# A change to a kernel

A Trainium2 kernel in raw Bass. Each change is traced through the code before it is run; then its result is given, and at the end why.

## The inputs

From the reference program:

~~~python
kernel_name = 'mk_gnn_resnorm_d4_gnn_r64_3ea19b'
~~~

The reference program's inputs, by name, type and shape:

~~~text
x: float32 [100000, 64]
src: int32 [50000]
dst: int32 [50000]
edge_attr_16: float32 [50000, 16]
L0_gnn_W: float32 [64, 64]
L0_gnn_c: float32 [1]
L1_gnn_W1_1: float32 [64, 64]
L1_gnn_W2_1: float32 [64, 64]
L1_gnn_W1_2: float32 [64, 64]
L1_gnn_W2_2: float32 [64, 64]
L2_gnn_W: float32 [64, 256]
L2_gnn_att_src: float32 [1, 4, 64]
L2_gnn_att_dst: float32 [1, 4, 64]
L2_gnn_bias: float32 [64]
L3_gnn_W: float32 [64, 64]
L3_gnn_a: float32 [144, 1]
~~~

## The kernel

This version passes the check below. Parts that the changes do not touch are left out, as marked.

~~~python
import itertools
import math
from contextlib import ExitStack
import concourse.bass as bass
from concourse import mybir
F32 = mybir.dt.float32
I32 = mybir.dt.int32
BF16 = mybir.dt.bfloat16
F16 = mybir.dt.float16
ALU = mybir.AluOpType
ACT = mybir.ActivationFunctionType
AX = mybir.AxisListType
P = 128
D = 64
HEADS = 4
N = 100000
E = 50000
GROUP = 8
NODES = P * GROUP
CH = -(-N // NODES)
# ... lines 21 to 23 left out
EDGES = P * JT
EC = -(-E // EDGES)
# ... lines 26 to 37 left out
RUN_STEPS = " ".join(f"run{j} head{(j - 1) % J}" for j in range(J))
LEVELS = 16
COLS = (1 << LEVELS) // P
# ... lines 41 to 47 stand in the diff
        self.n = i * unroll + r
        self.slot = r % unroll
        self.k = i + r // unroll
# ... lines 51 to 62 left out
class Engine:
    def __init__(self, sem, names):
        self.sem, self.names, self.next = sem, names.split(), 0
    def done(self, instruction, name):
        assert self.names[self.next % len(self.names)] == name, (name, self.names[self.next % len(self.names)])
        self.next += 1
# ... lines 69 to 74 stand in the diff
    def __call__(self, name):
        s = self.nc.alloc_semaphore(name)
# ... lines 77 to 86 left out
def lay_out_edges(nc, g, words, sem):
    ctx = ExitStack()
# ... lines 89 to 94 stand in the diff
        scat = [sb(f"lay_scat{s}", [P, T]) for s in range(ORDERS)]
        ends, at, at_f = sb("lay_ends", [1, 2]), sb("lay_at", [P, 1], I32), sb("lay_at_f", [P, 1])
        fix = [sb(f"lay_fix{s}", [P, 6]) for s in range(ORDERS)]
        diag = [sb(f"lay_diag{s}", [P, P]) for s in range(ORDERS)]
        link = [sb(f"lay_link{s}", [P, P]) for s in range(ORDERS)]
# ... lines 100 to 105 stand in the diff
            @block.gpsimd
            def _(gp):
                gp.iota(at[:, :], pattern=[[1, 1]], base=-1, channel_multiplier=T).then_inc(const, 1)
                gp.memset(ends[:, :], -1.0).then_inc(const, 1)
            @block.sync
            def _(sp):
                sp.wait_ge(const, 2)
                for s in range(ORDERS):
# ... lines 114 to 120 stand in the diff
                        sp.dma_start(key[s][q][:, :], g.keys[s][q:q + EP, :].rearrange("(p t) a -> p (t a)", p=P)).then_inc(loaded[s], 16)
                    sp.dma_start(other[s][:, :], g.others[s][:, :].rearrange("(p t) a -> p (t a)", p=P)).then_inc(loaded[s], 16)
                    sp.dma_start(g.contrib[s][:, :], g.contribs[s][:, :].rearrange("(p t) a -> p (t a)", p=P)).then_inc(loaded[s], 16)
            @block.vector
# ... lines 125 to 130 stand in the diff
                    before, now, after = key[s]
                    first, last = now[:, 0:1], now[:, T - 1:T]
# ... lines 133 to 150 left out
                    dve[s].done(v.tensor_tensor(on, whole, more[s][:, T - 1:T], ALU.mult), "c0")
# ... lines 152 to 183 left out
def set_up(nc, g, w, sem):
    ctx = ExitStack()
    with ctx:
        def sb(label, shape, dt=F32):
            return ctx.enter_context(nc.sbuf_tensor(f"su_{label}", shape, dt))
        ones = sb("ones", [D, P])
        w0 = sb("w0", [P, D])
        w_att = sb("w_att", [P, HEADS, D])
        att = sb("att", [P, 2, HEADS, D])
        prod = sb("prod", [P, 2, HEADS, D])
        summed = sb("summed", [P, 2, HEADS])
# ... lines 195 to 200 left out
        sum0 = sb("sum0", [P, 2])
# ... lines 202 to 205 left out
        const, loaded, pe_done, dve, pooled = (sem(f"su_{x}") for x in (
            "const", "loaded", "pe", "dve", "pooled"))
        with nc.Block() as block:
            @block.gpsimd
            def _(gp):
                gp.memset(g.ident[:, :], 0.0)
                gp.memset(g.zeros_bf[:, :], 0.0)
# ... lines 213 to 219 stand in the diff
                gp.memset(g.w1_pair[:, :, :], 0.0)
                gp.memset(g.w12_pair[:, :, :], 0.0)
                gp.memset(g.w00_pair[:, :, :], 0.0)
                gp.memset(g.ones[:, :], 1.0).then_inc(const, 1)
                gp.wait_ge(const, 1)
                gp.affine_select(out=g.ident[:, :], in_=g.ident[:, :], compare_op=ALU.not_equal, fill=1.0,
                                 base=0, pattern=[[-1, P]], channel_multiplier=1)
                gp.affine_select(out=g.earlier[:, :], in_=g.ones[:, :], compare_op=ALU.is_gt, fill=0.0,
                                 base=0, pattern=[[-1, P]], channel_multiplier=1).then_inc(const, 1)
# ... lines 229 to 231 left out
            def _(sp):
# ... lines 233 to 237 left out
                for a in range(2):
                    half = slice(a * D, (a + 1) * D)
# ... lines 240 to 261 left out
            def _(v):
# ... lines 263 to 269 left out
                v.wait_ge(const, 2)
                v.wait_ge(pe_done, 1)
                v.tensor_copy(g.k_row[:, :], colsum[:, :])
                step(v.tensor_copy(prod0[:, 1, :], w0[:, :]))
                step(v.tensor_tensor(prod0[:, 0, :], w0[:, :], g.k_row[:, :], ALU.mult))
# ... lines 275 to 284 stand in the diff
                step(v.tensor_scalar(g.k_cols[:, 0:1], g.k_cols[:, 0:1], EPS, None, ALU.mult))
                step(v.tensor_scalar(g.k_cols[:, 1:2], g.k_cols[:, 1:2], EPS * EPS, None, ALU.mult))
                step(v.tensor_tensor(prod[:, :, :, :].rearrange("p a h d -> p a (h d)"), att[:, :, :, :].rearrange("p a h d -> p a (h d)"),
# ... lines 288 to 301 left out
                for a in range(2):
                    half = slice(a * D, (a + 1) * D)
# ... lines 304 to 316 left out
def factors(nc, g, sem):
    ctx = ExitStack()
    with ctx:
        node, c = g.node, g.cs
# ... lines 321 to 330 stand in the diff
            @block.vector
# ... lines 332 to 436 left out
def place(nc, g, x, sem):
    ctx = ExitStack()
    with ctx:
        def sb(label, shape, dt=F32):
            return ctx.enter_context(nc.sbuf_tensor(f"pl_{label}", shape, dt))
        xin, row, x1 = sb("x", [P, 4, GROUP, D]), sb("row", [P, 4, GROUP, D + 4]), sb("x1", [P, 4, GROUP, D + 1])
        centred, squares, small = sb("centred", [P, 4, GROUP, D]), sb("squares", [P, 2, GROUP, D]), sb("small", [P, 4, 4, GROUP])
# ... lines 444 to 446 left out
        tailed, squared, rooted, scaled = (Engine(sem(f"pl_{q}"), q) for q in ("tails", "squares", "root", "x1"))
# ... lines 448 to 451 left out
        with nc.Block() as block:
# ... lines 453 to 458 left out
                            sp.wait_ge(shifted.sem, shifted.after(c0.n - 4, "centre"))
# ... lines 460 to 466 left out
                        sp.wait_ge(shifted.sem, shifted.after(c2.n, "shift"))
                        sp.nop(nofuse=True)
                        sp.wait_ge(tailed.sem, tailed.after(c2.n, "tails"))
# ... lines 470 to 487 left out
                        a.wait_ge(shifted.sem, shifted.after(n, "centre"))
# ... lines 489 to 500 left out
            def _(v):
                v.memset(x1[:, :, :, D:], 1.0).then_inc(ones, 1)
                def body(c0, c1, c2, c3):
# ... lines 504 to 507 left out
                        shifted.done(v.tensor_tensor(row[:, h, :, 0:D], xin[:, h, :, :], per_node("shift", n).to_broadcast([P, GROUP, D]), ALU.add), "shift")
                        if not (isinstance(n, int) and n < 4):
                            v.wait_ge(scaled.sem, scaled.after(n - 4, "x1"))
                        shifted.done(v.tensor_tensor(centred[:, h, :, :], xin[:, h, :, :], per_node("centre", n).to_broadcast([P, GROUP, D]), ALU.add), "centre")
                    if c2:
                        n, h, b = c2.n, c2.slot, c2.slot % 2
                        v.wait_ge(squared.sem, squared.after(n, "squares"))
# ... lines 515 to 519 left out
                    if c3:
                        n, h = c3.n, c3.slot
                        v.wait_ge(rooted.sem, rooted.after(n, "root"))
                        v.wait_ge(x1_stored[h], c3.k * 16)
# ... lines 524 to 529 stand in the diff
        self.turns, turned = {}, False
        for n, (level, m) in enumerate(self.steps):
            if (m >= IN_COLS) != turned:
                turned = not turned
                self.turns[n] = len(self.turns)
    def starts(self, n):
# ... lines 536 to 548 stand in the diff
    whole = ExitStack()
    with whole:
        words = whole.enter_context(nc.sbuf_tensor("sort_words", [P, ORDERS, 3, COLS], F32))
        ctx = ExitStack()
        with ctx:
            def sb(name, shape, dt=F32):
                return ctx.enter_context(nc.sbuf_tensor(name, shape, dt))
            def ps(name, shape):
                return ctx.enter_context(nc.psum_tensor(name, shape, F32))
            spare = sb("sort_spare", [P, ORDERS, 3, COLS // 2])
# ... lines 559 to 562 left out
            number = sb("sort_number", [P, COLS], I32)
            gray = sb("sort_gray", [P, COLS], I32)
            bit = sb("sort_bit", [P, COLS], I32)
# ... lines 566 to 575 stand in the diff
            flipped = [Engine(sem(f"sort_flipped{s}"), "flip") for s in range(ORDERS)]
            signs = Engine(sem("sort_signs"), "bit sign")
# ... lines 578 to 585 stand in the diff
                elif net.starts(n):
# ... lines 587 to 594 stand in the diff
                def _(sp):
                    sp.wait_ge(const, 1)
                    for s, key in enumerate((src, dst)):
                        sp.dma_start(keys[:, s, 0:ROW_E], key[0:P * ROW_E].rearrange("(p t) -> p t", t=ROW_E)).then_inc(loaded, 16)
                        sp.dma_start(keys[0:LAST_E, s, ROW_E:], key[P * ROW_E:E].rearrange("(p t) -> p t", t=1)).then_inc(loaded, 16)
# ... lines 600 to 604 left out
                    def body(c0):
# ... lines 606 to 612 stand in the diff
                                             .rearrange("(p j) k -> p (j k)", j=GROUP)).then_inc(x_loaded[h], 16)
                            else:
                                sp.dma_start(flat(xin[:, h, :, :]), chunk_rows(x, c0.n, D)).then_inc(x_loaded[h], 16)
                    stages(sp, CH, 4, 0, body, tail=1)
# ... lines 617 to 629 stand in the diff
                    def step(instruction):
                        nonlocal n
                        n += 1
                        instruction.then_inc(made, 1)
# ... lines 634 to 646 left out
                    def flip(s, n):
                        if not net.starts(n):
                            return
                        i = steps[n][0] - 1
                        if s == 0:
                            if i:
                                v.wait_ge(flipped[1].sem, flipped[1].after(i - 1, "flip"))
                            signs.done(v.tensor_scalar(bit[:, :], (gray if i else number)[:, :], max(i, 1), 1,
                                                       ALU.arith_shift_right, ALU.bitwise_and), "bit")
                            v.wait_ge(signs.sem, signs.after(i, "bit"))
                            signs.done(v.tensor_scalar(sign[:, :], bit[:, :], -2.0, 1.0, ALU.mult, ALU.add), "sign")
                            v.wait_ge(signs.sem, signs.after(i, "sign"))
                        if n:
                            v.wait_ge(compared[s].sem, compared[s].after(n - 1, "high"))
                        flipped[s].done(v.tensor_tensor(words[:, s, 0, :], words[:, s, 0, :], sign[:, :], ALU.mult), "flip")
                    def compare(s, n):
                        inputs_of(v, s, n)
                        low, high = net.halves(words[:, s, 0:1, :], n)
                        compared[s].done(v.tensor_tensor(net.kept(swap[:, s:s + 1, :], n)[:, 0], low[:, 0], high[:, 0], ALU.is_gt), "swap")
# ... lines 666 to 668 left out
                    def low(s, n):
                        low, high = net.halves(words[:, s, :, :], n)
                        v.wait_ge(copied[s].sem, copied[s].after(n, "spare"))
                        v.wait_ge(compared[s].sem, compared[s].after(n, "swap"))
                        compared[s].done(v.copy_predicated(low, every_word(s, n), high), "low")
                    def high(s, n):
# ... lines 675 to 706 stand in the diff
                        n = turn_step[k]
                        for s in range(ORDERS):
                            if net.starts(n):
                                t.wait_ge(flipped[s].sem, flipped[s].after(steps[n][0] - 1, "flip"))
                            t.wait_ge(compared[s].sem, compared[s].after(n - 1, "high"))
                            if s:
                                t.wait_ge(landed[0].sem, landed[0].after(k, "contrib"))
                            elif k:
                                t.wait_ge(landed[1].sem, landed[1].after(k - 1, "contrib"))
                            for w, name in enumerate(("key", "other", "contrib")):
# ... lines 717 to 779 stand in the diff
    H = HEADS if kind == "heads" else 1
    WOWN = D + 8
    LANDED = 16 * J
    WOTHER = {"heads": D + 8, "edge": D + 2}[kind]
# ... lines 784 to 788 left out
    ctx = ExitStack()
    with ctx:
        def sb(label, shape, dt=F32):
            return ctx.enter_context(nc.sbuf_tensor(f"{name}_{label}", shape, dt))
        def ps(label, shape):
            return ctx.enter_context(nc.psum_tensor(f"{name}_{label}", shape, F32))
# ... lines 795 to 798 left out
        other = sb("other", [P, RING, J, WOTHER])
# ... lines 800 to 856 left out
        summed = f"run{J - 1}" if kind == "edge" else f"run{J - 1}_{H - 1}"
        FIX = Chunk(0, NCH, RING)
        with nc.Block() as block:
# ... lines 860 to 953 left out
            def _(v):
# ... lines 955 to 1034 left out
                    sums_dve.done(v.tensor_tensor(weights_t[:, 0:count], state[:, h, 0:count, WACC], logs[:, b, 0, 0:count], ALU.mult), "w0")
# ... lines 1036 to 1044 left out
                def y_rows(c, count, b2):
                    n, b = c.n, c.slot % 2
                    v.wait_ge(end_pe.sem, end_pe.after(n, "back"))
                    if begun(c, 2):
                        v.wait_ge(x3_made.sem, x3_made.after(n - 2))
                    y_made.done(v.tensor_tensor(y[:, b, 0:count, :], back[:, 0:count, :], b2, ALU.add))
# ... lines 1051 to 1089 left out
                        dve.done(v.tensor_tensor(tmp[:, 0, :, 0], ot[:, :, 1], g.own_d[:, bass.ds(n * J, J), 0], ALU.add), "s1")
# ... lines 1091 to 1141 left out
                def running_sums(c):
# ... lines 1143 to 1163 left out
                    for j in range(J):
# ... lines 1165 to 1167 left out
                        for q in range(H):
# ... lines 1169 to 1171 left out
                            run = v.scalar_tensor_tensor(out=state[:, h, j, part], in0=before[:, part], scalar=ex[:, b, 0, j, q:q + 1],
# ... lines 1173 to 1241 left out
                fix_dve.done(v.tensor_tensor(rises[:, :, :], spread[:, :, :], g.pen_fix[s][:, :].unsqueeze(1).to_broadcast([P, H, P]), ALU.add), "high")
# ... lines 1243 to 1336 left out
                def turned_rows(c, count):
                    n = c.n
                    for i in range(4):
                        a.wait_ge(end_pe.sem, end_pe.after(n, f"z{i}"))
                        if not (isinstance(n, int) and n < 1):
                            a.wait_ge(end_pe.sem, end_pe.after(n - 1, "back"))
                        end_act.done(a.activation(z_t[:, 4 * i:4 * i + 4, :], z_turned[:, 4 * i:4 * i + 4, :], ACT.Copy), f"z{i}")
# ... lines 1344 to 1365 left out
                a.wait_ge(fix_pe.sem, fix_pe.after(0, "turned"))
# ... lines 1367 to 1380 left out
            def _(t):
# ... lines 1382 to 1407 left out
                def turn(c):
                    n = c.n
                    t.wait_ge(end_dve.sem, end_dve.after(n, "z"))
                    for i in range(4):
                        if not (isinstance(n, int) and n < 1):
                            t.wait_ge(end_act.sem, end_act.after(n - 1, f"z{i}"))
                        for r in range(4):
                            j, q = (4 * i + r) // 2, r % 2
                            last = t.transpose(z_turned[:, 4 * i + r, :], z[:, 0, j, q * P:(q + 1) * P], g.ident[:, :])
                        end_pe.done(last, f"z{i}")
# ... lines 1418 to 1437 left out
                t.wait_ge(fix_act.sem, fix_act.after(0, "turned"))
# ... lines 1439 to 1442 left out
                if kind == "heads":
                    c = FIX
                    turn(c)
                    convolved(c, 1)
# ... lines 1447 to 1459 stand in the diff
    return next(x.n + i for i, x in enumerate(c) if x)
def pair_rows(table, n, width):
    return table[bass.ds(n * 2 * NODES, 2 * NODES), :].rearrange("(q p j) k -> p q (j k)", q=2, p=P)
# ... lines 1463 to 1467 left out
def attend_edges0(nc, g, sem):
    name, s, RING, SKEW = "e0", 0, 4, 7
    W, COUNT, TOP, WSTATE = D + 4, D + 1, D + 2, D + 3
    NH2, S1, ZS, EZ = range(D, D + 4)
    ctx = ExitStack()
    with ctx:
        def sb(label, shape, dt=F32):
            return ctx.enter_context(nc.sbuf_tensor(f"{name}_{label}", shape, dt))
        def ps(label, shape):
            return ctx.enter_context(nc.psum_tensor(f"{name}_{label}", shape, F32))
        from_rows, to_rows = sb("from_rows", [P, RING, 2, J], I32), sb("to_rows", [P, RING, J], I32)
        first, same = sb("first", [P, RING, J], I32), sb("same", [P, RING, J])
        mine, other = sb("mine", [P, RING, J, W]), sb("other", [P, RING, J, W])
# ... lines 1481 to 1483 left out
        big, squares = sb("big", [P, 2, J, D]), sb("squares", [P, J, D])
# ... lines 1485 to 1491 left out
        att, low, exps, above, elu = (sb(q, [P, J, D]) for q in ("att", "low", "exps", "above", "elu"))
        z, z_squares, hp, y, y_squares = sb("z", [P, J, D]), sb("z_squares", [P, J, D]), sb("hp", [P, J, D]), sb("y", [P, 2, J, D]), sb("y_squares", [P, J, D])
        ball_t, small = sb("ball_t", [P, 11, J]), sb("small", [P, RING, 6, J])
        norm_t, row = sb("norm_t", [P, 2, 5, J]), sb("row", [P, RING, J, D + 1])
        turned = [ps(f"turned{i}", [P, 4, P]) for i in range(2)]
# ... lines 1497 to 1500 left out
        copied, turn, evac, product = (Step(sem(f"{name}_{q}"), 2) for q in ("copied", "turn", "evac", "product"))
# ... lines 1502 to 1508 left out
        centre = Engine(sem(f"{name}_centre"), "total centre spread var inverse")
# ... lines 1510 to 1611 left out
                    dve.done(v.tensor_tensor(big[:, 0, :, :], own_row_y[:, :, :], other_y[b][:, :, :], ALU.mult), "prod")
# ... lines 1613 to 1650 left out
                    dve.done(v.tensor_scalar(tmp[:, 14, :], tmp[:, 13, :], 1e-16, None, ALU.max), "low")
# ... lines 1652 to 1754 left out
                    ball.done(v.tensor_tensor(q[:, 8, :], q[:, 4, :], q[:, 6, :], ALU.mult), "s1")
# ... lines 1756 to 1781 left out
                    centre.done(v.scalar_tensor_tensor(out=rows, in0=per(q[:, 0, :], count), scalar=-1.0 / D, in1=rows, op0=ALU.mult, op1=ALU.add), "centre")
# ... lines 1783 to 1801 left out
                    v.wait_ge(centre.sem, centre.after(n, "centre"))
# ... lines 1803 to 1812 left out
                fix_dve.done(v.tensor_tensor(rises[:, :], spread[:, :], g.pen_fix[s][:, :], ALU.add), "high")
# ... lines 1814 to 1864 left out
                        a.wait_ge(dve.sem, dve.after(n, "low"))
# ... lines 1866 to 1929 left out
                    a.wait_ge(centre.sem, centre.after(n, "centre"))
# ... lines 1931 to 1944 left out
                a.wait_ge(fix_pe.sem, fix_pe.after(0, "turned"))
# ... lines 1946 to 1984 left out
                t.wait_ge(fix_act.sem, fix_act.after(0, "turned"))
# ... lines 1986 to 1990 left out
    ctx = ExitStack()
    with ctx:
        def sb(label, shape, dt=F32):
            return ctx.enter_context(nc.sbuf_tensor(f"{name}_{label}", shape, dt))
        def ps(label, shape):
            return ctx.enter_context(nc.psum_tensor(f"{name}_{label}", shape, F32))
# ... lines 1997 to 2004 left out
        agg, both, both_t = sb("agg", [P, J, D]), sb("both", [P, 2, J, 2 * D]), sb("both_t", [P, 2, 4, P])
# ... lines 2006 to 2009 left out
        y, squares = (sb(f"n_{q}", [P, 2, GROUP, D]) for q in ("y", "squares"))
# ... lines 2011 to 2014 left out
        turned = [ps(f"turned{i}", [P, 4, P]) for i in range(2)]
# ... lines 2016 to 2018 left out
        from_ready, gathered, kept, xh_stored, g2_kept = (sem.quad(f"{name}_{q}") for q in ("from_ready", "gathered", "kept", "xh_stored", "g2_kept"))
# ... lines 2020 to 2024 left out
        sums = Engine(sem(f"{name}_sums"), "agg u0 u1")
# ... lines 2026 to 2455 left out
    ctx = ExitStack()
    with ctx:
        def sb(label, shape, dt=F32):
            return ctx.enter_context(nc.sbuf_tensor(f"{name}_{label}", shape, dt))
        def ps(label, shape):
            return ctx.enter_context(nc.psum_tensor(f"{name}_{label}", shape, F32))
# ... lines 2462 to 2467 left out
        agg, both, both_t = sb("agg", [P, J, D]), sb("both", [P, 2, J, 2 * D]), sb("both_t", [P, 2, 4, P])
        y, squares, small = sb("y", [P, 2, J, D]), sb("squares", [P, J, D]), sb("small", [P, 4, J])
# ... lines 2470 to 2473 left out
        turned = [ps(f"turned{i}", [P, 4, P]) for i in range(3)]
# ... lines 2475 to 2481 left out
        acc, sums = Engine(sem(f"{name}_acc"), "flags " + RUN_STEPS), Engine(sem(f"{name}_sums"), "agg u0 u1")
# ... lines 2483 to 2631 left out
                def y_rows(c, count, x1):
                    n, b = c.n, c.slot % 2
                    v.wait_ge(product.sem, product.after(n))
                    if begun(c, 2):
                        v.wait_ge(x2_made.sem, x2_made.after(n - 2))
                    y_made.done(v.tensor_tensor(y[:, b, 0:count, :], result[:, 0:count, :], x1, ALU.add))
# ... lines 2638 to 2891 left out
    ctx = ExitStack()
    with ctx:
        def sb(label, shape, dt=F32):
            return ctx.enter_context(nc.sbuf_tensor(f"{name}_{label}", shape, dt))
# ... lines 2896 to 2898 left out
        steps, tails = Engine(sem(f"{name}_steps"), "fixed follow sent more last held ends close own"), sem(f"{name}_tails")
# ... lines 2900 to 2911 left out
                steps.done(v.tensor_copy(more[:, T - 1:], tail[:, heads:]), "last")
# ... lines 2913 to 2928 left out
def finish_edges(nc, g, out_rows, sem):
# ... lines 2930 to 2932 left out
    with ctx:
        def sb(label, shape, dt=F32):
            return ctx.enter_context(nc.sbuf_tensor(f"{name}_{label}", shape, dt))
        def ps(label, shape):
            return ctx.enter_context(nc.psum_tensor(f"{name}_{label}", shape, F32))
# ... lines 2938 to 3182 left out
                def y_rows(c, count):
                    n, b = c.n, c.slot % 2
                    v.wait_ge(product.sem, product.after(n))
                    v.wait_ge(kept_act.sem, kept_act.after(n))
                    if begun(c, 2):
                        v.wait_ge(out_made.sem, out_made.after(n - 2))
                    y_made.done(v.tensor_tensor(y[:, b, 0:count, :], result[:, 0:count, :], kept[:, b, 0:count, :], ALU.add))
# ... lines 3190 to 3331 left out
                def turned_rows(c):
                    n = c.n
                    a.wait_ge(turn.sem, turn.after(n))
                    if begun(c, 1):
                        a.wait_ge(product.sem, product.after(n - 1))
                    turn_copied.done(a.activation(p_t[:, :, :], turned[2][:, :, :], ACT.Copy))
# ... lines 3338 to 3418 left out
def gnn_kernel(nc, x, src, dst, edge_attr_16, L0_gnn_W, L0_gnn_c, L1_gnn_W1_1, L1_gnn_W2_1, L1_gnn_W1_2,
# ... lines 3420 to 3438 left out
    with ctx:
        def sb(name, shape, dt=F32):
            return ctx.enter_context(nc.sbuf_tensor(name, shape, dt))
# ... lines 3442 to 3448 stand in the diff
        g.own_a, g.fix_x2 = sb("own_a", [P, T + 1, HEADS]), sb("fix_x2", [P, D + 8])
# ... lines 3450 to 3459 left out
        g.first, g.head_at = ([sb(f"{q}{s}", [P, width], I32) for s in range(ORDERS)] for q, width in (("first", T), ("head_at", 1)))
        g.pen, g.contrib, g.same = ([sb(f"{q}{s}", [P, T]) for s in range(ORDERS)] for q in ("pen", "contrib", "same"))
# ... lines 3462 to 3469 stand in the diff
        factors(nc, g, sem)
# ... lines 3471 to 3496 left out
~~~

## The check

Each version is built for the chip and then run in the instruction-level simulator with its race detector on. The run must end, and the outputs must be finite and agree with the reference within bounds. A version can fail by a data race, a semaphore race, a deadlock, NaN or inf, wrong values, a read of memory that it has not written, or a refusal by the build. The simulator fills memory that was never written with NaN and refuses most reads of bytes that still belong to an earlier tile.

## Change 1, to the kernel above

~~~diff
--- before.py
+++ after.py
@@ -41,7 +41,7 @@
 IN_COLS = 9
 EPS, CLIP, LN_EPS, SLOPE = 1e-15, 0.98, 1e-5, 0.2
 NEG = -1e30
-ORDERS = 2
+ORDERS, STATS = 2, 5
 assert (N - (CH - 1) * NODES) % GROUP == 0 and EC == CH and EDGES == COLS and COLS == 1 << IN_COLS and T == J * NCH and CH == 2 * NCH
 class Chunk:
     def __init__(self, i, r, unroll):
@@ -69,6 +69,13 @@
         instruction.then_inc(self.sem, 1)
     def after(self, n, name):
         return n * len(self.names) + self.names.index(name) + 1
+class Step:
+    def __init__(self, sem, per=1):
+        self.sem, self.per = sem, per
+    def done(self, instruction):
+        instruction.then_inc(self.sem, 1)
+    def after(self, n, q=0):
+        return n * self.per + q + 1
 class Semaphores:
     def __init__(self, nc):
         self.nc, self.held, self.n = nc, [], 0
@@ -89,6 +96,7 @@
     with ctx:
         def sb(name, shape, dt=F32):
             return ctx.enter_context(nc.sbuf_tensor(name, shape, dt))
+        ordered = sb("lay_ordered", [P, ORDERS, 3, COLS])
         key = [[sb(f"lay_key{s}{q}", [P, T]) for q in range(3)] for s in range(ORDERS)]
         other = [sb(f"lay_other{s}", [P, T]) for s in range(ORDERS)]
         more = [sb(f"lay_more{s}", [P, T]) for s in range(ORDERS)]
@@ -100,6 +108,7 @@
         last_keys = [ctx.enter_context(nc.psum_tensor(f"lay_last_keys{s}", [P, P], F32)) for s in range(ORDERS)]
         linked = [ctx.enter_context(nc.psum_tensor(f"lay_linked{s}", [P, P], F32)) for s in range(ORDERS)]
         const, written = sem("lay_const"), sem("lay_written")
+        in_order = Step(sem("lay_in_order"), 6)
         loaded, spread, turned = sem.pair("lay_loaded"), sem.pair("lay_spread"), sem.pair("lay_turned")
         dve = [Engine(sem(f"lay_dve{s}"), "diag flags count c0 c1 c2 c3 link ready") for s in range(ORDERS)]
         with nc.Block() as block:
@@ -114,7 +123,8 @@
                     sp.dma_start(g.keys[s][0:1, :], ends[0:1, 0:1]).then_inc(written, 16)
                     sp.dma_start(g.keys[s][EP + 1:EP + 2, :], ends[0:1, 1:2]).then_inc(written, 16)
                     for w, table in enumerate((g.keys[s][1:EP + 1, :], g.others[s][:, :], g.contribs[s][:, :])):
-                        sp.dma_start(table.rearrange("(p t) a -> p (t a)", p=EC), words[0:EC, s, w, :]).then_inc(written, 16)
+                        sp.wait_ge(in_order.sem, in_order.after(0, 3 * s + w))
+                        sp.dma_start(table.rearrange("(p t) a -> p (t a)", p=EC), ordered[0:EC, s, w, :]).then_inc(written, 16)
                 sp.wait_ge(written, 16 * 5 * ORDERS)
                 for s in range(ORDERS):
                     for q in range(3):
@@ -125,6 +135,10 @@
             def _(v):
                 def need(s, name):
                     v.wait_ge(dve[s].sem, dve[s].after(0, name))
+                for s in range(ORDERS):
+                    for w in range(3):
+                        in_order.done(v.tensor_copy(ordered[:, s, w, :].rearrange("p (r m q) -> p r m q", r=4, q=4),
+                                                    words[:, s, w, :].rearrange("p (q m r) -> p r m q", q=4, r=4)))
                 v.wait_ge(const, 2)
                 v.tensor_copy(at_f[:, :], at[:, :])
                 for s in range(ORDERS):
@@ -213,7 +227,7 @@
                 gp.memset(g.half[:, :], 0.5)
                 gp.memset(ones[:, :], 1.0)
                 gp.memset(g.eps[:, :], EPS)
-                gp.memset(g.w0_pair[:, :, :], 0.0)
+                gp.memset(g.stat[:, :, :, :], 0.0)
                 gp.memset(g.w2_pair[:, :, :], 0.0)
                 gp.memset(g.a3_pair[:, :, :], 0.0)
                 gp.memset(g.w3_pair[:, :, :], 0.0)
@@ -275,10 +289,11 @@
                 step(v.tensor_reduce(sum0[:, :], prod0[:, :, :], AX.X, ALU.add))
                 for a in range(2):
                     half = slice(a * D, (a + 1) * D)
-                    v.tensor_copy(g.w0_pair[half, a, 0:D], w0[half, :])
                     v.tensor_copy(g.w00_pair[half, a, :], w0[half, :])
-                    v.tensor_copy(g.w0_pair[half, a, D:D + 2], sum0[half, :])
-                    v.memset(g.w0_pair[half, a, D + 2:], 1.0)
+                    v.tensor_copy(g.stat[half, 0, a, 0:2], sum0[half, :])
+                    v.memset(g.stat[half, 0, a, 2:3], 1.0)
+                    v.memset(g.stat[half, 1, a, 3:4], 1.0)
+                    v.memset(g.stat[half, 2, a, 4:5], 1.0)
                 step(v.tensor_reduce(g.k_cols[:, 0:1], g.k_row[:, :], AX.X, ALU.add))
                 step(v.tensor_tensor(prod0[:, 0, :], g.k_row[:, :], g.k_row[:, :], ALU.mult))
                 step(v.tensor_reduce(g.k_cols[:, 1:2], prod0[:, 0, :], AX.X, ALU.add))
@@ -321,10 +336,10 @@
         names = "n fs zeta a pn pc yn sp b t t2 m u s sg".split()
         tile = {x: ctx.enter_context(nc.sbuf_tensor(f"fa_{x}", [P, CH * GROUP], F32)) for x in names}
         A = {x: tile[x][:, :] for x in names}
-        for x in ("n2", "y2", "nh2", "s1", "zs", "ez", "shift", "centre"):
+        for x in ("nh2", "s1", "zs", "ez", "shift", "centre"):
             A[x] = node[x][:, :, :].rearrange("p c j -> p (c j)")
-        for i, x in enumerate(("yk", "sy", "sf")):
-            A[x] = g.tails[:, :, :, i].rearrange("p c j -> p (c j)")
+        for i, x in enumerate(("yk", "sy", "sf", "n2", "y2")):
+            A[x] = g.stats[:, :, :, i].rearrange("p c j -> p (c j)")
         to_act, from_act, dve = sem("fa_to_act"), sem("fa_from_act"), sem("fa_dve")
         asked = []
         with nc.Block() as block:
@@ -524,6 +539,7 @@
                         scaled.done(v.tensor_tensor(x1[:, h, :, 0:D], centred[:, h, :, :], per(small[:, h, 3, :]), ALU.mult), "x1")
                 stages(v, CH, 4, 3, body)
     sem.clear()
+COLUMN_BIT = (7, 8, 2, 3, 4, 5, 6, 0, 1)
 class Network:
     def __init__(self):
         self.steps = [(level, m) for level in range(1, LEVELS + 1) for m in range(level - 1, -1, -1)]
@@ -536,13 +552,12 @@
         return n < len(self.steps) and self.steps[n][1] == self.steps[n][0] - 1
     def distance(self, n):
         m = self.steps[n][1]
-        return 1 << (m - IN_COLS if m >= IN_COLS else m)
+        return 1 << (m - IN_COLS if m >= IN_COLS else COLUMN_BIT[m])
     def halves(self, tile, n):
         view = tile.rearrange("p w (g two d) -> p w g two d", two=2, d=self.distance(n))
         return view[:, :, :, 0, :], view[:, :, :, 1, :]
     def kept(self, tile, n):
         return tile.rearrange("p w (g d) -> p w g d", d=self.distance(n))
-TURN_AT = (30, 32, 39, 41, 48, 51, 57, 61, 67, 71, 77, 82, 88, 94)
 def sort_edges(nc, g, src, dst, l3_a, attr, x, sem):
     net = Network()
     steps, turns = net.steps, net.turns
@@ -566,10 +581,11 @@
             sign = sb("sort_sign", [P, COLS])
             turned = ps("sort_turned", [P, 3, COLS])
             xin = sb("pr_x", [P, 4, GROUP, D])
-            xt = sb("pr_xt", [P, 2, GROUP // 2, P])
-            squares = sb("pr_squares", [P, 2, 2, GROUP, D])
-            x_turned = ps("pr_turned", [P, GROUP // 2 * P])
-            prod = [[ps(f"pr_prod{h}{b}", [P, 2, 2, D + 3]) for b in range(2)] for h in range(2)]
+            xt, x_squares, y_squares = sb("pr_xt", [P, 4, NODES // 2]), sb("pr_x_squares", [P, 4, NODES // 2]), sb("pr_y_squares", [P, 2, NODES // 2])
+            sums = sb("pr_sums", [2 * STATS, 2, NODES // 2])
+            x_turned, y_t = ps("pr_turned", [P, NODES // 2]), ps("pr_y_t", [P, NODES // 2])
+            summed = [ctx.enter_context(nc.psum_tensor(f"pr_summed{b}", [2 * STATS, NODES // 2], F32)) for b in range(2)]
+            by_node = ps("pr_by_node", [P, 2, GROUP // 2, 2 * STATS])
             loaded, const, blank, made = (sem(f"sort_{q}") for q in ("loaded", "const", "blank", "made"))
             compared = [Engine(sem(f"sort_compared{s}"), "swap low high") for s in range(ORDERS)]
             copied = [Engine(sem(f"sort_copied{s}"), "spare") for s in range(ORDERS)]
@@ -578,8 +594,8 @@
             turned_pe = [Engine(sem(f"sort_turned_pe{s}"), "key other contrib") for s in range(ORDERS)]
             landed = [Engine(sem(f"sort_landed{s}"), "key other contrib") for s in range(ORDERS)]
             x_loaded = sem.quad("pr_loaded")
-            turn_act, turn_pe = Engine(sem("pr_act"), "xt n2"), Engine(sem("pr_pe"), "turn")
-            prod_act, prod_pe = Engine(sem("pr_prod_act"), "y2"), Engine(sem("pr_prod_pe"), "prod")
+            turn_pe, y_pe, sum_pe, node_pe = (Step(sem(f"pr_{q}")) for q in ("turn_pe", "y_pe", "sum_pe", "node_pe"))
+            x_act, y_act, sum_act, node_act = (Step(sem(f"pr_{q}"), k) for q, k in (("x_act", 2), ("y_act", 1), ("sum_act", 1), ("node_act", 1)))
             def inputs_of(engine, s, n):
                 if n in turns:
                     engine.wait_ge(landed[s].sem, landed[s].after(turns[n], "contrib"))
@@ -587,8 +603,6 @@
                     engine.wait_ge(flipped[s].sem, flipped[s].after(steps[n][0] - 1, "flip"))
                 else:
                     engine.wait_ge(compared[s].sem, compared[s].after(n - 1, "high"))
-            def turn_at(chunk):
-                return [k for k in range(len(turns)) if TURN_AT[k] == chunk]
             turn_step = {k: n for n, k in turns.items()}
             with nc.Block() as block:
                 @block.sync
@@ -606,7 +620,7 @@
                         if c0:
                             h = c0.slot
                             if not (isinstance(c0.n, int) and c0.n < 4):
-                                sp.wait_ge(turn_act.sem, turn_act.after(c0.n - 4, "n2"))
+                                sp.wait_ge(turn_pe.sem, turn_pe.after(c0.n - 4))
                                 sp.nop(nofuse=True)
                             if isinstance(c0.n, int) and c0.n == CH - 1:
                                 sp.dma_start(flat(xin[0:TAIL, h, :, :]), x[(CH - 1) * NODES:N, :]
@@ -617,13 +631,9 @@
                 @block.gpsimd
                 def _(gp):
                     gp.memset(keys[:, :, :], PAD_KEY).then_inc(const, 1)
-                    gp.iota(number[:, :], pattern=[[1, COLS]], base=0, channel_multiplier=COLS).then_inc(const, 1)
+                    gp.iota(number[:, :].rearrange("p (q m r) -> p q m r", q=4, r=4), pattern=[[1, 4], [4, COLS // 16], [COLS // 4, 4]], base=0, channel_multiplier=COLS).then_inc(const, 1)
                     gp.memset(words[:, :, 0:2, IN_E:], float(PAD_KEY)).then_inc(const, 1)
                     gp.memset(words[:, :, 2, IN_E:], 0.0).then_inc(const, 1)
-                    for n in range(len(steps)):
-                        for s in range(ORDERS):
-                            inputs_of(gp, s, n)
-                            copied[s].done(gp.tensor_copy(net.kept(spare[:, s, :, :], n), net.halves(words[:, s, :, :], n)[0]), "spare")
                 @block.vector
                 def _(v):
                     n = 0
@@ -675,32 +685,20 @@
                         low, high = net.halves(words[:, s, :, :], n)
                         v.wait_ge(compared[s].sem, compared[s].after(n, "low"))
                         compared[s].done(v.copy_predicated(high, every_word(s, n), net.kept(spare[:, s, :, :], n)), "high")
-                    flip(0, 0)
-                    compare(0, 0)
+                    for s in range(ORDERS):
+                        flip(s, 0)
+                        compare(s, 0)
                     for n in range(len(steps)):
-                        if n in turns:
-                            high(1, n - 1)
-                            flip(1, n)
-                            compare(0, n)
-                            low(0, n)
-                            high(0, n)
-                            flip(0, n + 1)
-                            if n + 1 not in turns:
-                                compare(0, n + 1)
-                            compare(1, n)
-                        else:
-                            low(0, n)
-                            if n:
-                                high(1, n - 1)
-                            high(0, n)
-                            flip(1, n)
-                            compare(1, n)
-                            flip(0, n + 1)
+                        for s in range(ORDERS):
+                            if n in turns:
+                                compare(s, n)
+                            low(s, n)
+                            high(s, n)
+                            flip(s, n + 1)
                             if n + 1 < len(steps) and n + 1 not in turns:
-                                compare(0, n + 1)
-                        low(1, n)
-                    high(1, len(steps) - 1)
-                    v.wait_ge(compared[1].sem, compared[1].after(len(steps) - 1, "high"))
+                                compare(s, n + 1)
+                    for s in range(ORDERS):
+                        v.wait_ge(compared[s].sem, compared[s].after(len(steps) - 1, "high"))
                 @block.tensor
                 def _(t):
                     def turn(k):
@@ -717,63 +715,89 @@
                                 for b in range(COLS // P):
                                     last = t.transpose(turned[:, w, b * P:(b + 1) * P], words[:, s, w, b * P:(b + 1) * P], g.ident[:, :])
                                 turned_pe[s].done(last, name)
-                    for n in range(CH + 1):
-                        for k in turn_at(n):
-                            turn(k)
-                        if n:
-                            m, b = n - 1, (n - 1) % 2
-                            t.wait_ge(turn_act.sem, turn_act.after(m, "xt"))
-                            if m >= 2:
-                                t.wait_ge(prod_act.sem, prod_act.after(m - 2, "y2"))
-                            for q in range(GROUP // 2):
-                                last = t.matmul(prod[b][q // 2][:, q % 2, :, :].rearrange("p a k -> p (a k)"),
-                                                lhsT=xt[:, b, q, :], rhs=g.w0_pair[:, :, :].rearrange("p a k -> p (a k)"),
-                                                start=True, stop=True)
-                            prod_pe.done(last, "prod")
+                    def turned_rows(m):
+                        t.wait_ge(x_loaded[m % 4], (m // 4 + 1) * 16)
+                        if m:
+                            t.wait_ge(x_act.sem, x_act.after(m - 1, 0))
+                        for q in range(GROUP // 2):
+                            last = t.transpose(x_turned[:, q * P:(q + 1) * P],
+                                               xin[:, m % 4, 2 * q:2 * q + 2, :].rearrange("p a d -> p (a d)"), g.ident[:, :])
+                        turn_pe.done(last)
+                    def projected(m):
+                        t.wait_ge(x_act.sem, x_act.after(m, 0))
+                        if m:
+                            t.wait_ge(y_act.sem, y_act.after(m - 1))
+                        y_pe.done(t.matmul(y_t[:, :], lhsT=g.w00_pair[:, :, :].rearrange("p a k -> p (a k)"), rhs=xt[:, m % 4, :], start=True, stop=True))
+                    def added(m):
+                        t.wait_ge(x_act.sem, x_act.after(m, 1))
+                        t.wait_ge(y_act.sem, y_act.after(m))
+                        if m >= 2:
+                            t.wait_ge(sum_act.sem, sum_act.after(m - 2))
+                        for i, rows in enumerate((xt[:, m % 4, :], x_squares[:, m % 4, :], y_squares[:, m % 2, :])):
+                            last = t.matmul(summed[m % 2][:, :], lhsT=g.stat[:, i, :, :].rearrange("p a k -> p (a k)"), rhs=rows, start=(i == 0), stop=(i == 2))
+                        sum_pe.done(last)
+                    def nodes(m):
+                        t.wait_ge(sum_act.sem, sum_act.after(m))
+                        if m >= 2:
+                            t.wait_ge(node_act.sem, node_act.after(m - 2))
+                        for q in range(GROUP // 2):
+                            last = t.transpose(by_node[:, m % 2, q, :], sums[:, m % 2, q * P:(q + 1) * P], g.ident[0:2 * STATS, 0:2 * STATS])
+                        node_pe.done(last)
+                    for n in range(len(steps)):
+                        if n in turns:
+                            turn(turns[n])
                         if n < CH:
-                            t.wait_ge(x_loaded[n % 4], (n // 4 + 1) * 16)
-                            if n:
-                                t.wait_ge(turn_act.sem, turn_act.after(n - 1, "xt"))
-                            for q in range(GROUP // 2):
-                                last = t.transpose(x_turned[:, q * P:(q + 1) * P],
-                                                   xin[:, n % 4, 2 * q:2 * q + 2, :].rearrange("p a d -> p (a d)"), g.ident[:, :])
-                            turn_pe.done(last, "turn")
+                            turned_rows(n)
+                        if 1 <= n <= CH:
+                            projected(n - 1)
+                        if 3 <= n <= CH + 2:
+                            added(n - 3)
+                        if 5 <= n <= CH + 4:
+                            nodes(n - 5)
                 @block.scalar
                 def _(a):
-                    def land(k):
-                        for s in range(ORDERS):
-                            for w, name in enumerate(("key", "other", "contrib")):
-                                a.wait_ge(turned_pe[s].sem, turned_pe[s].after(k, name))
-                                landed[s].done(a.activation(words[:, s, w, :], turned[:, w, :], ACT.Copy), name)
-                    for n in range(CH + 1):
-                        for k in turn_at(n):
-                            land(k)
+                    def land(s, k):
+                        for w, name in enumerate(("key", "other", "contrib")):
+                            a.wait_ge(turned_pe[s].sem, turned_pe[s].after(k, name))
+                            landed[s].done(a.activation(words[:, s, w, :], turned[:, w, :], ACT.Copy), name)
+                    def spare_copy(s, n):
+                        inputs_of(a, s, n)
+                        copied[s].done(a.activation(net.kept(spare[:, s, :, :], n), net.halves(words[:, s, :, :], n)[0], ACT.Copy), "spare")
+                    def x_rows(m):
+                        a.wait_ge(turn_pe.sem, turn_pe.after(m))
+                        if m >= 4:
+                            a.wait_ge(sum_pe.sem, sum_pe.after(m - 4))
+                        x_act.done(a.activation(xt[:, m % 4, :], x_turned[:, :], ACT.Identity, bias=g.eps[:, :]))
+                        a.wait_ge(x_act.sem, x_act.after(m, 0))
+                        x_act.done(a.activation(x_squares[:, m % 4, :], xt[:, m % 4, :], ACT.Square))
+                    def y_rows(m):
+                        a.wait_ge(y_pe.sem, y_pe.after(m))
+                        if m >= 2:
+                            a.wait_ge(sum_pe.sem, sum_pe.after(m - 2))
+                        y_act.done(a.activation(y_squares[:, m % 2, :], y_t[:, :], ACT.Square))
+                    def sums_out(m):
+                        a.wait_ge(sum_pe.sem, sum_pe.after(m))
+                        if m >= 2:
+                            a.wait_ge(node_pe.sem, node_pe.after(m - 2))
+                        sum_act.done(a.activation(sums[:, m % 2, :], summed[m % 2][:, :], ACT.Copy))
+                    def nodes_out(m):
+                        a.wait_ge(node_pe.sem, node_pe.after(m))
+                        node_act.done(a.activation(g.stats[:, m, :, :].rearrange("p j k -> p (j k)"), by_node[:, m % 2, :, :].rearrange("p q k -> p (q k)"), ACT.Copy))
+                    for n in range(len(steps)):
+                        if n in turns:
+                            land(0, turns[n])
+                        spare_copy(0, n)
+                        if 2 <= n <= CH + 1:
+                            y_rows(n - 2)
+                        if 4 <= n <= CH + 3:
+                            sums_out(n - 4)
+                        if n in turns:
+                            land(1, turns[n])
+                        spare_copy(1, n)
                         if n < CH:
-                            h, b = n % 4, n % 2
-                            a.wait_ge(turn_pe.sem, turn_pe.after(n, "turn"))
-                            if n >= 2:
-                                a.wait_ge(prod_pe.sem, prod_pe.after(n - 2, "prod"))
-                            turn_act.done(a.activation(xt[:, b, :, :].rearrange("p q m -> p (q m)"), x_turned[:, :],
-                                                       ACT.Identity, bias=g.eps[:, :]), "xt")
-                            a.wait_ge(x_loaded[h], (n // 4 + 1) * 16)
-                            if n >= 2:
-                                a.wait_ge(turn_act.sem, turn_act.after(n - 2, "n2"))
-                            for j in range(GROUP):
-                                last = a.activation(squares[:, 0, b, j, :], xin[:, h, j, :], ACT.Square, bias=g.eps[:, :],
-                                                    accum_out=g.node["n2"][:, n, j:j + 1])
-                            turn_act.done(last, "n2")
-                        if n:
-                            m, b = n - 1, (n - 1) % 2
-                            a.wait_ge(prod_pe.sem, prod_pe.after(m, "prod"))
-                            for i in range(2):
-                                a.activation(g.tails[:, m, 4 * i:4 * i + 4, :], prod[b][i][:, :, :, D:]
-                                             .rearrange("p q a k -> p (q a) k"), ACT.Copy)
-                            if m >= 2:
-                                a.wait_ge(prod_act.sem, prod_act.after(m - 2, "y2"))
-                            for j in range(GROUP):
-                                last = a.activation(squares[:, 1, b, j, :], prod[b][j // 4][:, j % 4 // 2, j % 2, 0:D], ACT.Square,
-                                                    accum_out=g.node["y2"][:, m, j:j + 1])
-                            prod_act.done(last, "y2")
+                            x_rows(n)
+                        if 6 <= n <= CH + 5:
+                            nodes_out(n - 6)
         sem.clear()
         lay_out_edges(nc, g, words, sem)
 def attend_edges(nc, g, name, s, kind, others, target, sem):
@@ -1447,13 +1471,6 @@
                     turn_x3(c)
                     score_x3(c)
     sem.clear()
-class Step:
-    def __init__(self, sem, per=1):
-        self.sem, self.per = sem, per
-    def done(self, instruction):
-        instruction.then_inc(self.sem, 1)
-    def after(self, n, q=0):
-        return n * self.per + q + 1
 def begun(c, back):
     return not (isinstance(c.n, int) and c.n < back)
 def round_of(c):
@@ -3442,7 +3459,7 @@
         g.ident = sb("ident", [P, P])
         g.zeros_bf = sb("zeros_bf", [P, 512], BF16)
         g.half = sb("half", [P, GROUP])
-        g.w0_pair, g.w2_pair = sb("w0_pair", [P, 2, D + 3]), sb("w2_pair", [P, 2, D + 8])
+        g.w2_pair, g.stat = sb("w2_pair", [P, 2, D + 8]), sb("stat", [P, 3, 2, STATS])
         g.a3_pair, g.w3_pair = sb("a3_pair", [P, 2, 2]), sb("w3_pair", [P, 2, D])
         g.w00_pair, g.w1_pair, g.w12_pair = (sb(q, [P, 2, D]) for q in ("w00_pair", "w1_pair", "w12_pair"))
         g.closer, g.own_d = [sb(f"closer{s}", [P, 1]) for s in range(ORDERS)], sb("own_d", [P, T + 1, 1])
@@ -3462,8 +3479,8 @@
         g.pen_fix, g.link = ([sb(f"{q}{s}", [P, P]) for s in range(ORDERS)] for q in ("pen_fix", "link"))
         of_nodes = ExitStack()
         g.node = {q: of_nodes.enter_context(nc.sbuf_tensor(f"node_{q}", [P, CH, GROUP], F32)) for q in
-                  "n2 y2 nh2 s1 zs ez shift centre".split()}
-        g.tails = of_nodes.enter_context(nc.sbuf_tensor("node_tails", [P, CH, GROUP, 3], F32))
+                  "nh2 s1 zs ez shift centre".split()}
+        g.stats = of_nodes.enter_context(nc.sbuf_tensor("node_stats", [P, CH, GROUP, STATS], F32))
         sem = Semaphores(nc)
         set_up(nc, g, w, sem)
         sort_edges(nc, g, src, dst, L3_gnn_a, edge_attr_16, x, sem)
~~~

### Trace

1. Inventory, in diff order.
- Constants: `STATS = 5`. `Step` moves up unchanged.
- `lay_out_edges`: new SBUF `ordered` [128,2,3,512] (12,288 B), semaphore `in_order` and six DVE copies. The DMA source changes from `words` to `ordered`.
- `set_up`: `w0_pair` gives way to `stat` [128,3,2,5].
- `factors`: `n2` and `y2` are read from `g.stats`.
- `COLUMN_BIT` changes `distance`; `TURN_AT` goes.
- `sort_edges` tiles: new `xt`, `x_squares`, `y_squares`, `sums`, and PSUM `y_t`, `summed`, `by_node`.
- Semaphores: `turn_pe, y_pe, sum_pe, node_pe, x_act, y_act, sum_act, node_act`.
- `sp` waits on `turn_pe`; the `iota` is permuted; the spare copies move from GpSimd to ScalarE; the DVE order is new; the PE and ACT loops run over `steps`.
- `gnn_kernel`: `stat` and `stats` replace `w0_pair`, `n2`, `y2` and `tails`.

2. Is the column permutation consistent? Physical column (q,m,r) has q in bits 7–8, m in bits 2–6 and r in bits 0–1. The iota gives q + 4m + 128r, so logical bits 0,1 sit at physical 7,8, and logical 7,8 at physical 0,1. `COLUMN_BIT = (7, 8, 2, 3, 4, 5, 6, 0, 1)` says the same, and the conditional is inside the shift. For m>=9 the turned blocks use partition bits, which are unchanged. A level starts with `flip(s, n + 1)` before the turn, in unturned layout, where `number` applies. `ordered` view (r m q) takes index 128r+4m+q. This agrees with the iota.

3. Do the layout copies precede the DMA? `in_order.done` increments six times in s,w order. `in_order.after(0, 3 * s + w)` asks 1 to 6. The last `v.wait_ge(compared[s].sem, ...)` of the sort completes the words before its block ends. Closed.

4. DVE order. First trip: `flip(0,0)`, `compare(0,0)`, `flip(1,0)`, `compare(1,0)`. `flip(1,·)` uses `sign`, whose completion the preceding `flip(0,·)` waited for on the same queue. The next rewrite waits `flipped[1].after(i - 1, "flip")`, already issued. At n=135, `starts(136)` is false and the `n + 1 < len(steps)` guard stops the compare. For two turns in a row (m=9, then m=8) the compare is skipped and made at the head of the next trip.

5. Spare copies on ACT. `spare_copy` waits `inputs_of`, so `high(n-1)`, the flip or the landing is complete before `spare` is overwritten. `low` waits `copied`. Shapes: d=256 gives g=1, d=1 gives g=256, equal on both sides. DVE's initial waits are in left-out lines, but the first copy waits `flipped`, as the GpSimd copy did.

6. Deadlock? ACT trip n: `land(0)`, spare 0, `y_rows(n-2)`, `sums_out(n-4)`, `land(1)`, spare 1, `x_rows(n)`, `nodes_out(n-6)`. PE trip n: turn, `turned_rows(n)`, `projected(n-1)`, `added(n-3)`, `nodes(n-5)`. `projected(n-1)` needs `y_act(n-2)` from ACT trip n, which needs `y_pe(n-2)` from PE trip n-1 and at most the turn of PE trip n. `sums_out(n-4)` needs `sum_pe(n-4)`, PE trip n-1. `x_rows(n)` needs `turn_pe(n)`, issued before anything blocking in PE trip n. The PE turn for s=1 needs `landed[0]`, which ACT issues before its copies. CH=98, so the last trip used is 103 of 136. No cycle.

7. Values. `stat[half,0,a,0:2]` gives yk and sy, index 2 gives sf, index 3 of block 1 sums x squares, index 4 of block 2 sums y squares. `factors` lists "yk","sy","sf","n2","y2". Row a*5+k transposes to by_node[p,q,a*5+k], and j=2q+a places it at q*10+a*5+k in `stats`. `y_t` uses `w00_pair`, zeroed first and filled per half. `stat` is zeroed by GpSimd before the DVE's `v.wait_ge(const, 2)`. Right.

8. Operand legality and space. `lhsT` is [128,10], moving 512 columns, output [10,512] in one bank; the `start` flag is on i=0 only. The transpose identity is 10×10 from partition 0. PSUM banks: `turned` 3, `x_turned` 1, `y_t` 1, `summed` 2, `by_node` 1 (2*4*10*4 = 320 B): exactly 8. SBUF grows by tens of KiB at most in short-lived scopes; the total cannot be formed from the printed lines.

9. Buffer reuse in SBUF. `xin` is read only by PE now, and `sp` waits `turn_pe.after(c0.n - 4)`. `xt` and `x_squares` (4 slots) wait `sum_pe.after(m - 4)`, which follows `projected(m-4)` because `added` waited `y_act`. `y_squares` waits `sum_pe(m-2)`; `sums` waits `node_pe(m-2)`. `x_act` counts 2m+1 and 2m+2. All closed.

10. PSUM by bank. `x_turned`: the write of m waits `x_act(m-1,0)`. `y_t`: waits `y_act(m-1)`. `summed`: two tensors, so two banks, each waiting `sum_act(m-2)`. `by_node`: both halves `by_node[:, m % 2, ...]` lie in one 320-byte tensor, hence one bank. Is the write of m ordered with the read of m-1? `nodes(m)` waits only `node_act.after(m - 2)` and `sum_act.after(m)`.

11. Run it with m=10. `nodes(10)` is PE trip 15; `nodes_out(9)` is ACT trip 15. Latest ACT event PE has required by then: `y_act(13)` through `projected(14)`, made early in ACT trip 15, before `x_rows(15)` and `nodes_out(9)`. So PE may write half 0 before, during or after ACT reads half 1. In the other direction, `nodes_out(9)` waits `node_pe.after(9)`, and `x_rows(15)` waits only `turn_pe(15)`, which precedes `nodes(10)` on PE. Neither precedes the other. The bytes differ, but both cover all four quadrants of the bank.

12. Can another wait close it? `added(12)` in PE trip 15 requires `x_act(12,1)`, `y_act(12)` and `sum_act(10)`, all from ACT trip 14 or earlier. Nothing names `node_act(m-1)`. The Trainium skill's page on PSUM states that TensorE writes and ScalarE reads of one bank and quadrant collide even at disjoint columns, and that the guard must be by bank, not address. From m=1 to m=97 the pair repeats, with ACT trip length set by DVE waits in `spare_copy(1, n)`, so overlap is possible repeatedly.

13. Weighing. Sort order, values, semaphore counts and progress all close. The one open access is the double-buffered `by_node` inside a single bank: `nodes(m)` against `nodes_out(m-1)`. No byte is shared, so a byte-only view would let it through, which leaves real doubt. By bank, nothing orders it. The forecast is a data race, as a PSUM bank conflict.

Verdict before the run: it fails with a data race (chance of passing: 42 in 100).

### Result

The version failed with a data race.

~~~text
PsumBankConflict: PSUM bank conflict (core 0): Activation READ(pr_by_node) and the earlier PE WRITE(pr_by_node) both use PSUM bank 7, partitions 0-31, and nothing orders them: the earlier instruction is PE instruction #55 and engine Activation is only synchronized with PE instructions through #47.
Prior Instruction I-2472 :  PE Matmult out=[dt.float32@pr_by_node_set+70:[[80, 128], [1, 10]]] in=[dt.float32@ident_set:[[128, 10], [1, 10]], dt.float32@pr_sums_set+896:[[1024, 10], [1, 128]]] start_tensor_calc=True stop_tensor_calc=True is_transpose=True tile_size=(32, 128) tile_position=(0, 0)  update:S[pr_node_pe]++1
Current Instruction I-4922 : ACT Activation wait:S[pr_node_pe]>=1 out=[dt.float32@node_stats_set:[[3920, 128], [1, 40]]] in=[dt.float32@pr_by_node_set:[[80, 128], [1, 40]], 0, 1, 0] func=ActivationFunctionType.Copy  update:S[pr_node_act]++1
~~~

## Trying a fix

Steps 10 to 13 found this fault. At m = 1, offset 70 is the last transpose of `nodes(1)`, PE #55. `nodes_out(0)` follows `x_rows(6)`, which covers PE only through #47, the end of `turned_rows(6)`. Waiting for `node_act.after(m - 1)` guards bank 7 whole, and no ninth bank is free.

~~~diff
--- before.py
+++ after.py
@@ -739,6 +739,6 @@
                     def nodes(m):
                         t.wait_ge(sum_act.sem, sum_act.after(m))
-                        if m >= 2:
-                            t.wait_ge(node_act.sem, node_act.after(m - 2))
+                        if m:
+                            t.wait_ge(node_act.sem, node_act.after(m - 1))
                         for q in range(GROUP // 2):
                             last = t.transpose(by_node[:, m % 2, q, :], sums[:, m % 2, q * P:(q + 1) * P], g.ident[0:2 * STATS, 0:2 * STATS])
~~~

Each write of `by_node` now follows the ScalarE read of the previous chunk, and each read already waits for its own write. Progress holds: `nodes(m)` in PE trip m + 5 needs the end of ACT trip m + 5, whose PE inputs are that trip's turn and `turned_rows`, or older work. No tile or semaphore is added. The other PSUM tensors are guarded by bank; the remaining risk is a hidden fault in SBUF space or left-out lines. Chance of passing: 88 in 100.

The patched version passed the check.

The pass confirms the one-line wait: the conflict is gone and nothing it hid appears, though the patched version was not run on a chip. The patch cures the fault, since each write into the shared bank now follows the preceding read of it. It gives up the overlap of `nodes(m)` with `nodes_out(m - 1)`, so the second half of `by_node` no longer buys one. The other double-buffered PSUM tensor, `summed`, has two banks and needs no mending.

## Why change 1 failed

The rule is that PSUM is guarded by bank and quadrant. The Trainium skill's PSUM page states that a TensorE write and a ScalarE read there raise `PSUM_COLLISION` even at disjoint columns, that colliding reads mostly return wrong data, and that this can arise when they overlap in time. Before the change, `prod[b]` was a separate pair of PSUM tensors for each parity, so a wait on chunk m-2 was enough.

The trace in hindsight. The forecast was right. Steps 10 to 12 decided it: same bank, `nodes(m)` guarded only by m-2, both directions checked. The run met it at the first pair in the trace's range, while the trace worked m=10.

False, step 11: "`x_rows(15)` waits only `turn_pe(15)`". It also waits `sum_pe.after(11)`, since m >= 4; `added(11)` is in PE trip 14, before `nodes(10)`, so the conclusion stands.

False, step 6: `turn_pe(n)` is not "issued before anything blocking in PE trip n". `turned_rows(n)` itself waits `x_loaded` and, from n=1, `x_act(n-1, 0)`, and in a turn trip `turn(turns[n])` with its waits comes first. The ACT events these name come before `x_rows(n)` on ACT, so they close no cycle there.

Step 5 leaned on DVE waits in left-out lines, and step 8 formed no SBUF total. The patched version keeps those parts, so its pass settles those doubts for this check. The doubt in step 13, whether disjoint bytes would be let through, is settled by the message.

To carry over. When a small PSUM tensor is double-buffered, compute whether both halves lie in one 2 KiB bank and touch the same quadrant. If they do, the TensorE write of one half must be ordered with the other engine's read of the other half, directly or through other waits. A wait on chunk m-2 alone does not do that.
